# A change to a kernel

A Trainium2 kernel in Tile for eight cores. Each change is traced through the code before it is run; then its result is given, and at the end why.

## The inputs

From the reference program:

~~~python
kernel_name = 'mk_macaron_d1_jaxref_r8_a9ba8a'
_drawn_inputs = setup_float32
def setup_float32(seed: int=0):
    np.random.seed(seed)
    _w = jnp.asarray
    def _L0_attn_setup():
        import jax, jax.numpy as jnp
        import numpy as np
        NUM_HEADS = 16
        key = jax.random.key(0)
        x = jax.random.normal(key, (4, 256, 128), dtype=jnp.float32)
        return {'x': x}
    _L0_attn_in = _L0_attn_setup()
    def _L0_ffn_setup():
        import jax, jax.numpy as jnp
        import numpy as np
        D_MODEL = 128
        NUM_EXPERTS = 8
        TOP_K = 2
        B, S = (4, 256)
        key = jax.random.key(0)
        ks = jax.random.split(key, 7)
        scale_in = 1.0 / np.sqrt(D_MODEL)
        scale_hid = 1.0 / np.sqrt(2 * D_MODEL)
        return {'x': jax.random.normal(ks[0], (B, S, D_MODEL), dtype=jnp.float32), 'Wg': jax.random.normal(ks[1], (D_MODEL, NUM_EXPERTS), dtype=jnp.float32) * scale_in, 'bg': jnp.zeros((NUM_EXPERTS,), dtype=jnp.float32), 'W1': jax.random.normal(ks[2], (NUM_EXPERTS, D_MODEL, 2 * D_MODEL), dtype=jnp.float32) * scale_in, 'b1': jnp.zeros((NUM_EXPERTS, 2 * D_MODEL), dtype=jnp.float32), 'W2': jax.random.normal(ks[3], (NUM_EXPERTS, 2 * D_MODEL, D_MODEL), dtype=jnp.float32) * scale_hid, 'b2': jnp.zeros((NUM_EXPERTS, D_MODEL), dtype=jnp.float32)}
    _L0_ffn_in = _L0_ffn_setup()
    _d = {'L0_attn_x': _L0_attn_in['x'], 'L0_ffn_Wg': _L0_ffn_in['Wg'], 'L0_ffn_bg': _L0_ffn_in['bg'], 'L0_ffn_W1': _L0_ffn_in['W1'], 'L0_ffn_b1': _L0_ffn_in['b1'], 'L0_ffn_W2': _L0_ffn_in['W2'], 'L0_ffn_b2': _L0_ffn_in['b2']}
    _x0 = _d['L0_attn_x']
    _d['L0_attn_x'] = jax.random.normal(jax.random.fold_in(jax.random.key(0), 1), (16, 512, 128), dtype=_x0.dtype)
    del _x0
    return _d
def setup_float32(seed=0):
    import zlib
    import numpy as np
    out = dict(_drawn_inputs(seed))
    spreads = {'L0_ffn_bg': (0.0, 0.1), 'L0_ffn_b1': (0.0, 0.1), 'L0_ffn_b2': (0.0, 0.1)}
    factors = {}
    for name, (base, spread) in spreads.items():
        noise = np.random.default_rng([zlib.crc32(name.encode()), seed]).standard_normal(out[name].shape)
        drawn = base * np.exp(spread * noise) if base else spread * noise
        out[name] = jnp.asarray(drawn.astype(out[name].dtype))
    for name, factor in factors.items():
        out[name] = (out[name] * factor).astype(out[name].dtype)
    return out
def setup_inputs():
    return {k: jnp.asarray(v).astype(jnp.bfloat16) for k, v in setup_float32(0).items()}
~~~

## The kernel

This version passes the check below.

~~~python
import numpy as np
import ml_dtypes
import concourse.bass as bass
from concourse import mybir
BF = mybir.dt.bfloat16
F32 = mybir.dt.float32
AF = mybir.ActivationFunctionType
OP = mybir.AluOpType
AX = mybir.AxisListType
P = 128
NE = 8
NH = 16
SHIFT = 40.0
GUARD = 72.0
WARM = 30
def input_shard_spec():
    return {"L0_attn_x": (("core_a", "core_b", "hbm"), None, None)}
def _constants():
    ident = np.eye(P, dtype=np.float32)
    center = np.eye(P, dtype=np.float32)
    center[P - 1, :] = -1.0
    center[:, P - 1] = 0.0
    mean = np.full((P, P), -1.0 / 512.0, dtype=np.float32)
    last = np.zeros((P, P), dtype=np.float32)
    last[0, P - 1] = 1.0
    d = np.arange(P) % 32
    cols = np.zeros((P, 2), dtype=np.float32)
    cols[:, 0] = np.where(d < 8, GUARD / 0.5, 0.0)
    cols[:, 1] = d == 9
    return np.concatenate([ident, center, mean, last, cols], axis=1).astype(ml_dtypes.bfloat16)
def kernel(tc, ins, outs):
    nc = tc.nc
    x_in, out = ins["L0_attn_x"], outs[0]
    cst_dram = nc.inline_tensor(_constants(), name="cst")
    NCST = P * 4 + 2
    import contextlib
    with contextlib.ExitStack() as es:
        es.enter_context(tc.block(schedule_with_timeline_sim=True))
        cp = es.enter_context(tc.sbuf_pool(name="const", bufs=1))
        wk = es.enter_context(tc.sbuf_pool(name="work", bufs=2))
        sm = es.enter_context(tc.sbuf_pool(name="small", bufs=4))
        ep = es.enter_context(tc.sbuf_pool(name="e", bufs=1))
        ps_z = es.enter_context(tc.psum_pool(name="ps_z", bufs=2))
        ps_f = es.enter_context(tc.psum_pool(name="ps_f", bufs=1))
        ps_m = es.enter_context(tc.psum_pool(name="ps_m", bufs=1))
        dp = es.enter_context(tc.tile_pool(name="dram", bufs=2, space=bass.MemoryType.DRAM))
        sc_es = contextlib.ExitStack()
        ps_sc = sc_es.enter_context(tc.psum_pool(name="ps_sc", bufs=2))
        x0 = cp.tile([P, 4, P], BF, name="x0")
        nc.sync.dma_start(out=x0[:], in_=x_in[0, :, :].rearrange("(p k) d -> p k d", k=4))
        wgr = cp.tile([P, NE], BF, name="wgr")
        nc.sync.dma_start(out=wgr[:], in_=ins["L0_ffn_Wg"][:, :])
        x1in = cp.tile([P, 4, P], BF, name="x1in")
        nc.sync.dma_start(out=x1in[:], in_=x_in[1, :, :].rearrange("(p k) d -> p k d", k=4))
        bgr = cp.tile([1, NE], BF, name="bgr")
        nc.sync.dma_start(out=bgr[:], in_=ins["L0_ffn_bg"][:].rearrange("(o e) -> o e", o=1))
        cst = cp.tile([P, NCST], BF, name="cst")
        nc.scalar.dma_start(out=cst[:], in_=cst_dram[:, :])
        b1r = cp.tile([1, NE * 256], BF, name="b1r")
        nc.scalar.dma_start(out=b1r[:], in_=ins["L0_ffn_b1"][:, :].rearrange("(o e) h -> o (e h)", o=1))
        w1 = cp.tile([P, NE, 256], BF, name="w1")
        for q in range(2):
            nc.scalar.dma_start(out=w1[:, 4 * q : 4 * q + 4, :], in_=ins["L0_ffn_W1"][4 * q : 4 * q + 4, :, :].rearrange("e d h -> d e h"))
        b2 = cp.tile([P, P], BF, name="b2")
        nc.vector.memset(b2[:], 0.0)
        nc.sync.dma_start(out=b2[0:NE, :], in_=ins["L0_ffn_b2"][:, :])
        w2 = cp.tile([P, NE, 2, P], BF, name="w2")
        nc.sync.dma_start(out=w2[:], in_=ins["L0_ffn_W2"][:, :, :].rearrange("e (p c) d -> p e (c d)", c=2))
        xs_in = [x0, x1in]
        eps = cp.tile([P, 1], F32, name="eps")
        nc.vector.memset(eps[:], 1e-5)
        nshift = cp.tile([P, 1], F32, name="nshift")
        nc.vector.memset(nshift[:], -SHIFT)
        mhalf = cp.tile([P, 4, 1], F32, name="mhalf")
        nc.gpsimd.memset(mhalf[:], -0.5)
        ident = cst[:, 0:P]
        center = cst[:, P : 2 * P]
        ones = cst[:, 2 * P : 3 * P]
        lastrow = cst[0:1, 3 * P : 4 * P]
        gcols = cp.tile([P, 2], F32, name="gcols")
        nc.gpsimd.tensor_copy(gcols[:], cst[:, 4 * P : 4 * P + 2])
        hot = cp.tile([P, 1], BF, name="hot")
        nc.gpsimd.memset(hot[:], 1.0)
        ident32 = cp.tile([P, P], F32, name="ident32")
        nc.scalar.copy(ident32[:], ident)
        nc.scalar.preload_act_table_set("natural_log_exp_and_others")
        xa_s, cx_s = [], []
        for i in range(3):
            v = cp.tile([P, 4, P], F32, name=f"xa{i}")
            nc.gpsimd.memset(v[:, :, P - 1 : P], 1.0)
            xa_s.append(v)
            v = cp.tile([P, 4, P], BF, name=f"cx{i}")
            nc.gpsimd.memset(v[:], 0.0)
            cx_s.append(v)
        turn = [0]
        warm = cp.tile([P, 256], BF, name="warm")
        nc.vector.memset(warm[:], 0.0)
        def warm_up(n):
            w = ps_z.tile([P, 256], F32, tag="z", name="w")
            for _ in range(n):
                nc.tensor.matmul(w[:], lhsT=warm[:, 0:P], rhs=warm[:, 0:256], start=True, stop=True)
        def fill(n):
            w = ps_z.tile([P, 512], F32, tag="z", name="w")
            for _ in range(n):
                nc.tensor.matmul(w[:], lhsT=warm[:, 0:P], rhs=cst[:, 0:512], start=True, stop=True)
        wg = cp.tile([P, 2, NE], BF, name="wg")
        def prep_wg():
            t = ps_f.tile([P, NE], F32, tag="f", name="t")
            nc.tensor.matmul(t[:], lhsT=center, rhs=wgr[:], start=True, stop=False)
            nc.tensor.matmul(t[:], lhsT=lastrow, rhs=bgr[:], start=False, stop=True)
            nc.vector.tensor_copy(wg[:, 0, :], t[:])
            nc.vector.tensor_tensor(wg[:, 1, :], t[:], wg[:, 0, :], OP.subtract)
        w1c = cp.tile([P, NE, 2, P], BF, name="w1c")
        def prep_w1():
            for q in range(2):
                t = ps_sc.tile([P, 2, 512], F32, tag="sc", name="t")
                for i in range(2):
                    qq = 2 * q + i
                    nc.tensor.matmul(t[:, i, :], lhsT=center, rhs=w1[:, 2 * qq : 2 * qq + 2, :], start=True, stop=False)
                    nc.tensor.matmul(t[:, i, :], lhsT=lastrow, rhs=b1r[:, qq * 512 : qq * 512 + 512], start=False, stop=True)
                for i in range(2):
                    src = t[:, i, :].rearrange("q (e p c) -> q e c p", c=2, e=2)
                    dst = w1c[:, 4 * q + 2 * i : 4 * q + 2 * i + 2, :, :]
                    nc.scalar.copy(dst, src)
        xm = []
        va = cp.tile([P, 8, 4, 4, 32], BF, name="va")
        xhT = cp.tile([P, 8, 512], BF, name="xhT")
        mus = cp.tile([P, 8], F32, name="mus")
        over = cp.tile([P, 2], BF, name="over")
        def prep_attn_tiles():
            for g in range(4):
                nc.gpsimd.memset(va[:, 2 * g : 2 * g + 2], 0.0)
                nc.gpsimd.memset(va[:, 2 * g : 2 * g + 2, :, :, 8:9], 1.0)
            v = cp.tile([P, 4, 4, 512], BF, name="xm")
            for g in range(4):
                nc.gpsimd.memset(v[:, g], 0.0)
            xm.append(v)
        x1 = [cp.tile([P, 4, P], F32, name=f"x1_{b}") for b in range(2)]
        x2 = [cp.tile([P, 4, P], F32, name=f"x2_{b}") for b in range(2)]
        xo = [cp.tile([P, 4, P], BF, name=f"xo_{b}") for b in range(2)]
        def ln_stats(src, nk, pool_pow=False):
            st = sm.tile([P, nk, 6], F32, tag="st", name="st")
            mv = sm.tile([P, nk, 2], F32, tag="mv", name="mv")
            for k in range(nk):
                nc.vector.bn_stats(st[:, k, :], src[:, k, :])
            for k in range(nk):
                nc.vector.bn_aggr(mv[:, k, :], st[:, k, :])
            rs = sm.tile([P, nk, 1], F32, tag="rs", name="rs")
            if pool_pow:
                nc.gpsimd.tensor_scalar(out=rs[:], in0=mv[:, :, 1:2], scalar1=1e-5, scalar2=None, op0=OP.add)
                nc.gpsimd.tensor_tensor(rs[:], rs[:], mhalf[:, 0:nk, :], OP.pow)
            else:
                nc.scalar.activation(rs[:], mv[:, :, 1:2], AF.Ln, bias=eps[:])
                nc.scalar.activation(rs[:], rs[:], AF.Exp, scale=-0.5)
            return mv, rs
        def ffn_prep(src, tagp, busy=False, bcast=0):
            pool, tag = tagp
            nk = src.shape[1]
            N = nk * P
            mv, rs = ln_stats(src, nk, busy)
            i = turn[0] % 3
            turn[0] += 1
            xa, cx = xa_s[i], cx_s[i]
            for k in range(nk):
                nc.vector.tensor_scalar(out=xa[:, k, 0 : P - 1], in0=src[:, k, 0 : P - 1], scalar1=mv[:, k, 0:1], scalar2=rs[:, k, :], op0=OP.subtract, op1=OP.mult)
            pt = pool.tile([P, N], F32, tag=tag, name="pt")
            for k in range(nk):
                nc.tensor.transpose(pt[:, k * P : k * P + P], xa[:, k, :], ident32[:])
            xT = wk.tile([P, N], BF, tag="xT", name="xT", bufs=4)
            if busy:
                nc.vector.tensor_copy(xT[:], pt[:])
            else:
                nc.scalar.copy(xT[:], pt[:])
            xl = wk.tile([P, N], BF, tag="xl", name="xl")
            nc.vector.tensor_tensor(xl[:], pt[:], xT[:], OP.subtract)
            p = [xT]
            yield p
            lg = pool.tile([P, nk, NE], F32, tag=tag, name="lg")
            for k in range(nk):
                ks = slice(k * P, k * P + P)
                nc.tensor.matmul(lg[:, k, :], lhsT=xT[:, ks], rhs=wg[:, 0, :], start=True, stop=False)
                nc.tensor.matmul(lg[:, k, :], lhsT=xT[:, ks], rhs=wg[:, 1, :], start=False, stop=False)
                nc.tensor.matmul(lg[:, k, :], lhsT=xl[:, ks], rhs=wg[:, 0, :], start=False, stop=True)
            m8 = sm.tile([P, nk, 8], F32, tag="m8", name="m8")
            for k in range(nk):
                nc.vector.max(m8[:, k, :], lg[:, k, :])
            d = sm.tile([P, nk, NE], F32, tag="d", name="d")
            nc.vector.tensor_tensor(d[:], lg[:], m8[:, :, 0:1].to_broadcast([P, nk, NE]), OP.subtract)
            mk = sm.tile([P, nk, NE], F32, tag="mk", name="mk")
            nc.vector.tensor_tensor(mk[:], lg[:], m8[:, :, 1:2].to_broadcast([P, nk, NE]), OP.is_ge)
            ex = sm.tile([P, nk, NE], F32, tag="ex", name="ex")
            nc.scalar.activation(ex[:], d[:], AF.Exp)
            ew = sm.tile([P, nk, NE], F32, tag="ew", name="ew")
            nc.vector.tensor_tensor(ew[:], ex[:], mk[:], OP.mult)
            s = sm.tile([P, nk, 1], F32, tag="s", name="s")
            nc.vector.reduce_sum(s[:], ew[:], axis=AX.X)
            r = sm.tile([P, nk, 1], F32, tag="r", name="r")
            nc.vector.reciprocal(r[:], s[:])
            c32 = wk.tile([P, nk, NE], F32, tag="c32", name="c32", bufs=4)
            nc.vector.scalar_tensor_tensor(out=c32[:], in0=ew[:], scalar=0.5, in1=r[:].to_broadcast([P, nk, NE]), op0=OP.mult, op1=OP.mult)
            nc.vector.tensor_copy(cx[:, 0:nk, 0:NE], c32[:])
            p.extend([cx, c32])
            yield p
            ct = pool.tile([P, N], BF, tag=tag, name="ct")
            for k in range(nk):
                nc.tensor.transpose(ct[:, k * P : k * P + P], cx[:, k, :], ident)
            combT = wk.tile([P, N], BF, tag="combT", name="combT", bufs=4)
            nc.vector.tensor_copy(combT[:], ct[:])
            cb_all = None
            if bcast:
                cd = dp.tile([bcast, N], BF, tag="cd", name="cd")
                nc.gpsimd.dma_start(out=cd[:], in_=combT[NE - bcast : NE, :])
                cb_all = wk.tile([P, bcast, N], BF, tag="cball", name="cball", bufs=1)
                nc.gpsimd.dma_start(out=cb_all[:], in_=cd[:].rearrange("(o e) n -> o (e n)", o=1).to_broadcast([P, bcast * N]))
            p.extend([combT, cb_all])
            yield p
        class Ffn:
            def __init__(self, src, dst, prep, ytag, how, split=False):
                self.src, self.dst, self.prep, self.ytag, self.how = src, dst, prep, ytag, how
                self.nk = src.shape[1]
                self.split = split
                self.N = self.nk * P
                self.y = self.acc = None
                self.h = {}
                self.xe = {}
            def second(self, out_t, h, e, first, last):
                for k in range(self.nk):
                    for c in range(2):
                        nc.tensor.matmul(out_t[:, k, :], lhsT=h[:, c, k * P : k * P + P], rhs=w2[:, e, c, :], start=(first and c == 0), stop=(last and c == 1), skip_group_check=True)
            def z(self, e, zt, wide, eng, cs=(0, 1)):
                N, nk, how = self.N, self.nk, self.how[e]
                if 0 in cs:
                    self.cb(e)
                    self.h[e] = wk.tile([P, 2, N], BF, tag="h", name="h", bufs=4)
                xe, h = self.xe[e], self.h[e]
                w = 2 if wide else 1
                for c0 in range(0, 2, w):
                    if c0 not in cs:
                        continue
                    z = zt[0].tile([P, w, N], F32, tag=zt[1], name="z", bufs=2)
                    for c in range(w):
                        nc.tensor.matmul(z[:, c, :], lhsT=w1c[:, e, c0 + c, :], rhs=xe[:], start=True, stop=True)
                    hs = h[:, c0 : c0 + w, :]
                    if how == "s":
                        cbs = self.prep[4][:, e - NE + self.prep[4].shape[1], :]
                        nc.vector.scalar_tensor_tensor(out=hs, in0=z[:], scalar=0.0, in1=cbs.unsqueeze(1).to_broadcast([P, w, N]), op0=OP.max, op1=OP.mult)
                    elif eng == "v":
                        nc.vector.tensor_scalar(out=hs, in0=z[:], scalar1=0.0, scalar2=None, op0=OP.max)
                    else:
                        nc.scalar.activation(hs, z[:], AF.Relu)
            def cb(self, e):
                if e in self.xe:
                    return
                N, nk, how = self.N, self.nk, self.how[e]
                xe = self.prep[0]
                if how == "p":
                    cx = self.prep[1]
                    cb = ps_z.tile([P, N], BF, tag="z", name="cb")
                    for k in range(nk):
                        nc.tensor.transpose(cb[:, k * P : k * P + P], cx[:, k, e : e + 1].to_broadcast([P, P]), ident)
                    xt = xe
                    xe = wk.tile([P, N], BF, tag="xse", name="xse", bufs=6)
                    nc.vector.tensor_tensor(xe[:], xt[:], cb[:], OP.mult)
                self.xe[e] = xe
            def s(self, e, yt=None):
                yt = yt or (ps_z, "z")
                nk, how, h = self.nk, self.how[e], self.h.pop(e)
                if how == "a":
                    if self.acc is None:
                        self.acc = wk.tile([P, nk, P], F32, tag="acc", name="acc")
                    ye = yt[0].tile([P, nk, P], F32, tag=yt[1], name="ye")
                    self.second(ye, h, e, True, True)
                    for k in range(nk):
                        nc.vector.scalar_tensor_tensor(
                            out=self.acc[:, k, :], in0=ye[:, k, :], scalar=self.prep[2][:, k, e : e + 1],
                            in1=(self.src if e == 0 else self.acc)[:, k, :], op0=OP.mult, op1=OP.add)
                    return
                if self.y is None:
                    self.y = self.ytag[0].tile([P, nk, P], F32, tag=self.ytag[1], name="y")
                    combT = self.prep[3]
                    for k in range(nk):
                        nc.tensor.matmul(self.y[:, k, :], lhsT=combT[:, k * P : k * P + P], rhs=b2[:], start=(k == 0), stop=False, skip_group_check=True)
                self.second(self.y, h, e, False, e == NE - 1)
                if e == NE - 1 and self.split:
                    for k in range(self.nk):
                        nc.vector.tensor_tensor(self.dst[:, k, :], self.y[:, k, :], (self.src if self.acc is None else self.acc)[:, k, :], OP.add)
                elif e == NE - 1:
                    nc.vector.tensor_tensor(self.dst, self.y[:], self.src if self.acc is None else self.acc[:], OP.add)
        def attn_prep(b, tagp, tagq):
            pool, tag = tagp
            mv, rs = ln_stats(x1[b], 4, True)
            v = va[:, 4 * b : 4 * b + 4]
            for k in range(4):
                nc.vector.tensor_scalar(
                    out=v[:, :, k, :, 0:8], in0=x1[b][:, k, :].rearrange("p (g r d) -> p g r d", g=4, d=8),
                    scalar1=mv[:, k, 0:1], scalar2=rs[:, k, :], op0=OP.subtract, op1=OP.mult)
            sq = sm.tile([P, 4, 4, 4, 8], F32, tag="sq", name="sq", bufs=2)
            for k in range(4):
                nc.gpsimd.tensor_tensor(sq[:, :, k], v[:, :, k, :, 0:8], v[:, :, k, :, 0:8], OP.mult)
            mu = tagq[0].tile([P, 4], F32, tag=tagq[1], name="mu")
            for g in range(4):
                for k in range(4):
                    nc.tensor.matmul(mu[:, g : g + 1], lhsT=v[:, g, k].rearrange("p r c -> p (r c)"), rhs=ones[:, 0:1], start=(k == 0), stop=(k == 3))
            nc.vector.tensor_copy(mus[:, 4 * b : 4 * b + 4], mu[:])
            for gg in range(2):
                yield xhT
                pt = (tagp, tagq)[gg][0].tile([P, 2, 512], BF, tag=(tagp, tagq)[gg][1], name="pt")
                for g in range(2):
                    for k in range(4):
                        nc.tensor.transpose(pt[:, g, k * P : k * P + P], v[:, 2 * gg + g, k].rearrange("p r c -> p (r c)"), ident)
                for g in range(2):
                    gi = 4 * b + 2 * gg + g
                    nc.vector.tensor_scalar(out=xhT[:, gi, :], in0=pt[:, g, :], scalar1=mus[:, gi : gi + 1], scalar2=None, op0=OP.add)
            guard(b, sq)
            guard_mean(b)
            yield xhT
        def attn_prep0():
            mv, rs = ln_stats(x1[0], 4)
            yield 0
            v = va[:, 0:4]
            sq = sm.tile([P, 4, 4, 4, 8], F32, tag="sq", name="sq", bufs=2)
            for k in range(4):
                nc.vector.tensor_scalar(
                    out=v[:, :, k, :, 0:8], in0=x1[0][:, k, :].rearrange("p (g r d) -> p g r d", g=4, d=8),
                    scalar1=mv[:, k, 0:1], scalar2=rs[:, k, :], op0=OP.subtract, op1=OP.mult)
                nc.gpsimd.tensor_tensor(sq[:, :, k], v[:, :, k, :, 0:8], v[:, :, k, :, 0:8], OP.mult)
            n2 = sm.tile([P, 68], F32, tag="n2", name="n2", bufs=2)
            n2v = n2[:, 0:64].rearrange("p (g k r) -> p g k r", g=4, k=4)
            def norms(k0, k1):
                for k in range(k0, k1):
                    nc.vector.reduce_sum(n2v[:, :, k, :], sq[:, :, k], axis=AX.X)
            mu = ps_z.tile([P, 4], F32, tag="z", name="mu")
            for g in range(4):
                for k in range(4):
                    nc.tensor.matmul(mu[:, g : g + 1], lhsT=v[:, g, k].rearrange("p r c -> p (r c)"), rhs=ones[:, 0:1], start=(k == 0), stop=(k == 3))
            norms(0, 2)
            nc.vector.tensor_copy(mus[:, 0:4], mu[:])
            nc.vector.scalar_tensor_tensor(out=n2[:, 64:68], in0=mus[:, 0:4], scalar=gcols[:, 0:1], in1=mus[:, 0:4], op0=OP.mult, op1=OP.mult)
            norms(2, 4)
            top = sm.tile([P, 1], F32, tag="top", name="top", bufs=2)
            pts = []
            for gg in range(2):
                pool, tag = ((ps_m, "m"), (ps_z, "z"))[gg]
                pt = pool.tile([P, 2, 512], BF, tag=tag, name="pt")
                for g in range(2):
                    for k in range(4):
                        nc.tensor.transpose(pt[:, g, k * P : k * P + P], v[:, 2 * gg + g, k].rearrange("p r c -> p (r c)"), ident)
                pts.append(pt)
            for g in range(4):
                nc.vector.tensor_scalar(out=xhT[:, g, :], in0=pts[g // 2][:, g % 2, :], scalar1=mus[:, g : g + 1], scalar2=None, op0=OP.add)
                if g == 0:
                    nc.vector.reduce_max(top[:], n2[:], axis=AX.X)
                    yield 1
                    nc.vector.tensor_scalar(out=over[:, 0:1], in0=top[:], scalar1=GUARD, scalar2=None, op0=OP.is_gt)
                if g == 1:
                    yield 2
            yield 3
        n2s, flag = [], []
        def guard(b, sq):
            n2 = sm.tile([P, 68], F32, tag="n2", name="n2", bufs=2)
            nc.vector.reduce_sum(n2[:, 0:64], sq[:].rearrange("p g k r d -> p (g k r) d"), axis=AX.X)
            n2s.append(n2)
        def guard_mean(b):
            n2 = n2s[0]
            mb = mus[:, 4 * b : 4 * b + 4]
            nc.vector.scalar_tensor_tensor(out=n2[:, 64:68], in0=mb, scalar=gcols[:, 0:1], in1=mb, op0=OP.mult, op1=OP.mult)
            top = sm.tile([P, 1], F32, tag="top", name="top", bufs=2)
            nc.vector.reduce_max(top[:], n2[:], axis=AX.X)
            nc.vector.tensor_scalar(out=over[:, b : b + 1], in0=top[:], scalar1=GUARD, scalar2=None, op0=OP.is_gt)
        bias0 = cp.tile([P, 1], F32, name="bias0")
        def hold(tagp):
            t = tagp[0].tile([P, 1], F32, tag=tagp[1], name="t")
            nc.tensor.matmul(t[:], lhsT=ones, rhs=over[:, 0:1], start=True, stop=True)
            nc.vector.tensor_scalar(out=bias0[:], in0=t[:], scalar1=1e30, scalar2=-SHIFT, op0=OP.mult, op1=OP.add)
        def guard_flag(tagp):
            cnt = tagp[0].tile([1, 1], F32, tag=tagp[1], name="cnt")
            for b in range(2):
                nc.tensor.matmul(cnt[:], lhsT=over[:, b : b + 1], rhs=hot[:], start=(b == 0), stop=(b == 1))
            fl = cp.tile([1, 1], mybir.dt.int32, name="fl")
            nc.vector.tensor_copy(fl[:], cnt[:])
            flag.append(fl)
        def true_max():
            rv = nc.values_load(flag[0][0:1, 0:1], min_val=0, max_val=2 * P,
                                skip_runtime_bounds_check_because="a count of partitions, only compared with zero")
            with tc.If(rv > 0, preferred_fallthrough_block=False):
                sa = ep.tile([P, 8, 4, 4, 8], F32, tag="sa", name="sa")
                xq = ep.tile([P, 512], BF, tag="xq", name="xq")
                xi = ep.tile([P, 512], BF, tag="xi", name="xi")
                vi = ep.tile([P, 4, 4, 32], BF, tag="vi", name="vi")
                mi = sm.tile([P, 1], F32, tag="mi", name="mi", bufs=1)
                ex = ep.tile([P, 4, 512], BF, tag="sex", name="ex")
                po = ep.tile([P, 512], F32, tag="po", name="po")
                ai = sm.tile([P, 4, 4, 8], F32, tag="ai", name="ai", bufs=1)
                mx = sm.tile([P, 4, 4], F32, tag="mx", name="mx", bufs=1)
                rd = sm.tile([P, 4, 4, 1], F32, tag="srd", name="srd", bufs=1)
                with tc.For_i(0, 8, 1) as i:
                    nc.vector.tensor_copy(vi[:], va[:, bass.ds(i, 1)].squeeze(1))
                    nc.vector.tensor_copy(xi[:], xhT[:, bass.ds(i, 1), :].squeeze(1))
                    nc.vector.tensor_copy(mi[:], mus[:, bass.ds(i, 1)])
                    for r in range(4):
                        rows = slice(32 * r, 32 * r + 32)
                        for I in range(0, 4, 2):
                            sc = ps_sc.tile([P, 2, 512], F32, tag="sc", name="sc")
                            for j in range(2):
                                nc.tensor.matmul(sc[:, j, :], lhsT=xi[rows, (I + j) * P : (I + j) * P + P], rhs=xi[rows, :], start=True, stop=True)
                            nc.vector.reduce_max(mx[:, I : I + 2, r], sc[:], axis=AX.X)
                    nc.vector.tensor_scalar(out=vi[:, :, :, 9], in0=mx[:], scalar1=-1.0, scalar2=None, op0=OP.mult)
                    nc.vector.tensor_scalar(out=xi[:], in0=xi[:], scalar1=gcols[:, 1:2], scalar2=None, op0=OP.add)
                    pt = ps_m.tile([P, 512], BF, tag="m", name="pt")
                    for k in range(4):
                        nc.tensor.transpose(pt[:, k * P : k * P + P], vi[:, k].rearrange("p r c -> p (r c)"), ident)
                    nc.vector.tensor_scalar(out=xq[:], in0=pt[:], scalar1=mi[:], scalar2=None, op0=OP.add)
                    pv = ps_z.tile([P, 512], F32, tag="z", name="pv")
                    for r in range(4):
                        rows = slice(32 * r, 32 * r + 32)
                        for J in range(0, 4, 2):
                            sc = ps_sc.tile([P, 2, 512], F32, tag="sc", name="sc")
                            for j in range(2):
                                nc.tensor.matmul(sc[:, j, :], lhsT=xi[rows, (J + j) * P : (J + j) * P + P], rhs=xq[rows, :], start=True, stop=True)
                            nc.scalar.activation(ex[:, J : J + 2, :], sc[:], AF.Exp)
                        for j in range(4):
                            nc.tensor.matmul(pv[rows, :], lhsT=vi[:, j, r, :], rhs=ex[:, j, :], start=(j == 0), stop=(j == 3), skip_group_check=True)
                    nc.vector.tensor_copy(po[:], pv[:])
                    pt = ps_m.tile([P, 4, 4, 32], F32, tag="m", name="pt")
                    for k in range(4):
                        nc.tensor.transpose(pt[:, k].rearrange("p r c -> p (r c)"), po[:, k * P : k * P + P], ident32[:])
                    nc.vector.reciprocal(rd[:], pt[:, :, :, 8:9])
                    nc.vector.tensor_tensor(ai[:], pt[:, :, :, 0:8], rd[:].to_broadcast([P, 4, 4, 8]), OP.mult)
                    nc.vector.tensor_copy(sa[:, bass.ds(i, 1)].squeeze(1), ai[:])
                for b in range(2):
                    for k in range(4):
                        dst = x1[b][:, k, :].rearrange("p (g r d) -> p g r d", g=4, d=8)
                        nc.vector.tensor_tensor(dst, sa[:, 4 * b : 4 * b + 4, k], dst, OP.add)
                nc.vector.tensor_copy(x2[0][:, 3, :], x1[0][:, 3, :])
                nc.vector.memset(va[:, :, :, :, 0:8], 0.0)
                nc.vector.memset(xhT[:], 0.0)
        def mask(b, k0, k1):
            for r in range(4):
                rows = slice(32 * r, 32 * r + 32)
                nc.gpsimd.tensor_copy(xm[0][rows, :, r, k0 * P : k1 * P], xhT[rows, 4 * b : 4 * b + 4, k0 * P : k1 * P])
        def score(sc_ap, b, h, J, n0, n1, full):
            g, r = h // 4, 32 * (h % 4)
            xh = xhT[:, 4 * b : 4 * b + 4]
            if full:
                nc.tensor.matmul(sc_ap, lhsT=xm[0][:, g, h % 4, J * P : J * P + P], rhs=xh[:, g, n0 * P : n1 * P], start=True, stop=True)
            else:
                nc.tensor.matmul(sc_ap, lhsT=xh[r : r + 32, g, J * P : J * P + P], rhs=xh[r : r + 32, g, n0 * P : n1 * P], start=True, stop=True)
        def attn(b, res, rt):
            a3 = ep.tile([P, 4, 4, 4, P], BF, tag="a3", name="a3", bufs=2)
            a20 = [ep.tile([P, 4, 4, P], BF, tag=f"a20_{g}", name="a20") for g in range(4)]
            a1 = ep.tile([P, 4, 2, 4, P], BF, tag="a1", name="a1")
            t3 = ep.tile([P, 4, 3, 4, P], BF, tag="t3", name="t3")
            t2 = ep.tile([P, 4, 2, 4, P], BF, tag="t2", name="t2")
            t1 = ep.tile([P, 4, 1, 4, P], BF, tag="t1", name="t1")
            bias = bias0 if b == 0 else nshift
            def blk(J, I, h):
                g, r = h // 4, h % 4
                u, v = 2 * (g // 2) + r // 2, 2 * (r % 2) + g % 2
                if J == 3:
                    return a3[:, g, I, r, :]
                if J == 2 and I <= 2:
                    return a20[g][:, I, r, :]
                if J == 0 and I == 0:
                    return a20[g][:, 3, r, :]
                if J == 1 and I <= 1:
                    return a1[:, u, I, v, :]
                if I == 3:
                    return t3[:, g, J, r, :]
                if I == 2:
                    return t2[:, g, J, r, :]
                return t1[:, u, 0, v, :]
            res.append(blk)
            for u in range(NH // 2):
                sc = ps_sc.tile([P, 2, 4, P], F32, tag="sc", name="sc")
                for q in range(2):
                    score(sc[:, q, :, :], b, 2 * u + q, 3, 0, 4, u >= rt)
                if b == 0 and u == 0:
                    hold(Z)
                g, r = u // 2, 2 * (u % 2)
                nc.scalar.activation(a3[:, g, :, r : r + 2, :].rearrange("p i h c -> p h i c"), sc[:], AF.Exp, bias=bias[:])
                if u % 2 == 1:
                    nc.sync.dma_start_transpose(out=t3[:, g].rearrange("p i h c -> p (i h) c"), in_=a3[:, g, 0:3].rearrange("p i h c -> p (i h c)"))
                yield u
            for u in range(NH // 2):
                sc = ps_sc.tile([P, 2, 4, P], F32, tag="sc", name="sc")
                for q in range(2):
                    score(sc[:, q, 0:3, :], b, 2 * u + q, 2, 0, 3, True)
                    score(sc[:, q, 3, :], b, 2 * u + q, 0, 0, 1, True)
                g, r = u // 2, 2 * (u % 2)
                nc.scalar.activation(a20[g][:, :, r : r + 2, :].rearrange("p i h c -> p h i c"), sc[:], AF.Exp, bias=bias[:])
                if u % 2 == 1:
                    nc.sync.dma_start_transpose(out=t2[:, g].rearrange("p i h c -> p (i h) c"), in_=a20[g][:, 0:2].rearrange("p i h c -> p (i h c)"))
                yield u
            for u in range(NH // 4):
                sc = ps_sc.tile([P, 4, 2, P], F32, tag="sc", name="sc")
                hb = (u // 2) * 8 + (u % 2) * 2
                for gg in range(2):
                    for q in range(2):
                        score(sc[:, 2 * q + gg, :, :], b, hb + 4 * gg + q, 1, 0, 2, True)
                nc.scalar.activation(a1[:, u].rearrange("p i h c -> p h i c"), sc[:], AF.Exp, bias=bias[:])
                nc.sync.dma_start_transpose(out=t1[:, u].rearrange("p i h c -> p (i h) c"), in_=a1[:, u, 0].rearrange("p h c -> p (h c)"))
                yield u
        def attn_pv(b, blk, I, tagp):
            pv = tagp[0].tile([P, NH, 16], F32, tag=tagp[1], name="pv")
            for q in range(4):
                for h in range(4 * q, 4 * q + 4):
                    for j in range(4):
                        nc.tensor.matmul(pv[:, h, 0:9], lhsT=blk(j, I, h), rhs=va[:, 4 * b + h // 4, j, h % 4, 0:9], start=(j == 0), stop=(j == 3))
                if q < 3:
                    yield q
            rd = sm.tile([P, NH, 1], F32, tag="rd", name="rd")
            if b == 0:
                nc.vector.tensor_scalar(out=rd[:], in0=pv[:, :, 8:9], scalar1=1e-30, scalar2=None, op0=OP.max)
                nc.vector.reciprocal(rd[:], rd[:])
            else:
                nc.vector.reciprocal(rd[:], pv[:, :, 8:9])
            at = sm.tile([P, NH, 8], F32, tag="at", name="at")
            nc.vector.tensor_tensor(at[:], pv[:, :, 0:8], rd[:].to_broadcast([P, NH, 8]), OP.mult)
            nc.vector.tensor_tensor(x2[b][:, I, :], at[:].rearrange("p h d -> p (h d)"), x1[b][:, I, :], OP.add)
            yield 3
        def gather(every, b, k0, k1):
            n = (k1 - k0) * P
            src = xo[b][:, k0:k1, :].rearrange("p k d -> p (k d)")
            dst = every[:, :, b, k0 * P : k1 * P]
            with tc.collective(replica_groups=[list(range(8))], shared_outs=[dst], sems=1) as cc:
                (recv,) = cc.sems
                inc = cc.remote_dma_broadcast_einops(dst, src, remote_sem=recv, repeat="R p f -> S p R f")
                cc.wait_inc(recv, inc, acquire=[dst])
            nc.sync.dma_start(out=out[:, :, :].rearrange("(r b) (p k) d -> p b r k d", b=2, k=4)[:, b, :, k0:k1, :], in_=dst)
        F, M, Z, SC = (ps_f, "f"), (ps_m, "m"), (ps_z, "z"), (ps_sc, "sc")
        hp = tc.high_priority
        def run(g, n=99):
            r = None
            for _ in range(n):
                v = next(g, None)
                if v is None:
                    return r
                r = v
            return r
        def hrun(g, n=99):
            with hp():
                return run(g, n)
        p0, p1 = ffn_prep(xs_in[0][:], M), ffn_prep(xs_in[1][:], F, bcast=3)
        f = Ffn(xs_in[0][:], x1[0][:], run(p0, 1), M, "aapppppp", split=True)
        prep_wg()
        prep_w1()
        warm_up(WARM)
        blks = []
        with tc.manual_schedule(engines={mybir.EngineType.PE}):
            hrun(p0, 1)
            f.z(0, SC, False, "a")
            f.z(1, SC, True, "a")
            f1 = Ffn(xs_in[1][:], x1[1][:], run(p1, 1), F, "pppppsss")
            with hp():
                f.cb(2)
                f.cb(3)
            f.s(0, M)
            f.s(1, SC)
            f.z(2, SC, True, "a")
            hrun(p0, 1)
            run(p1, 1)
            f.cb(4)
            for e in range(3, NE):
                f.z(e, SC, True, "a")
                f.s(e - 1)
                if e + 2 < NE:
                    f.cb(e + 2)
                if e == 5:
                    run(p1, 1)
                if e == 6:
                    f1.cb(0)
            f1.cb(1)
            f1.cb(2)
            f.s(7)
            prep_attn_tiles()
        with tc.manual_schedule(engines={mybir.EngineType.PE, mybir.EngineType.Activation, mybir.EngineType.DVE}):
            f1.z(0, SC, True, "a")
            f1.z(1, SC, True, "a")
            pa = attn_prep0()
            run(pa, 1)
            f1.cb(3)
            f1.s(0)
            f1.z(2, SC, True, "a")
            f1.cb(4)
            f1.s(1)
            f1.z(3, SC, True, "a")
            run(pa, 1)
            f1.z(4, SC, True, "a")
            at = attn(0, blks, 4)
            run(pa, 1)
            run(at, 1)
            run(pa)
            f1.s(2)
            mask(0, 3, 4)
            mask(0, 0, 3)
        with tc.manual_schedule(engines={mybir.EngineType.PE}):
            pa = attn_prep(1, F, F)
            for u in range(20):
                if u > 0:
                    run(at, 1)
                for e, c in {1: [(5, 0)], 2: [(5, 1), (6, 0)], 3: [(6, 1)], 4: [(7, 0), (7, 1)]}.get(u, []):
                    f1.z(e, Z, False, "v", (c,))
                if 1 <= u < 6:
                    f1.s(2 + u)
                if u in (8, 9):
                    fill(1)
                if 10 <= u < 13:
                    hrun(pa, 1)
                if u == 11:
                    pv3 = attn_pv(0, blks[0], 3, M)
                if 11 <= u < 15:
                    hrun(pv3, 1)
                if u == 15:
                    pv2 = attn_pv(0, blks[0], 2, F)
                if u in (15, 16, 18):
                    hrun(pv2, 1)
                if u == 17:
                    guard_flag(M)
            fill(2)
        true_max()
        with tc.manual_schedule(engines={mybir.EngineType.PE}):
            mask(1, 3, 4)
            mask(1, 0, 3)
            at = attn(1, blks, 2)
            pv0, pv1, pv3 = attn_pv(0, blks[0], 0, F), attn_pv(0, blks[0], 1, F), None
            for u in range(20):
                run(at, 1)
                if u == 0:
                    fill(4)
                if u == 1:
                    hrun(pv2, 1)
                if 2 <= u < 6:
                    hrun(pv0, 1)
                if u in (7, 9, 11, 12):
                    hrun(pv1, 1)
                if u == 7:
                    pc = ffn_prep(x2[0][:, 2:4, :], M, busy=True)
                    fc = Ffn(x2[0][:, 2:4, :], xo[0][:, 2:4, :], hrun(pc, 1), M, "aapppppp")
                if u == 8:
                    fc.z(0, Z, True, "v")
                if u == 9:
                    hrun(pc, 1)
                    fc.z(1, Z, True, "v")
                if u == 11:
                    fc.s(0, M)
                if u == 12:
                    fc.cb(2)
                if u == 13:
                    fc.s(1, M)
                    fc.z(2, Z, True, "v")
                if u == 14:
                    hrun(pc, 1)
                    fc.cb(3)
                    pv3 = attn_pv(1, blks[1], 3, F)
                if u in (14, 16, 18):
                    hrun(pv3, 1)
                if u in (15, 17, 19):
                    e = (u - 11) // 2
                    fc.s(e)
                    fc.z(e + 1, Z, True, "v")
                    fc.cb(e + 2)
                if u == 18:
                    pd = ffn_prep(x2[0][:, 0:2, :], Z, busy=True)
                    fd = Ffn(x2[0][:, 0:2, :], xo[0][:, 0:2, :], hrun(pd, 1), None, "aapppppp")
            sc_es.close()
            ps_t = es.enter_context(tc.psum_pool(name="ps_t", bufs=1))
            A, B, ZZ = (ps_t, "pa"), (ps_t, "pb"), (ps_t, "zz")
            fd.ytag = A
            pa = ffn_prep(x2[1][:, 2:4, :], B)
            pb = ffn_prep(x2[1][:, 0:2, :], A)
            pvs = [pv3, None] + [g for I in (2, 0, 1) for g in [attn_pv(1, blks[1], I, F)] * 4 + [None] * 2]
            seq = [(fc, 5), (fc, 6), (fc, 7)] + [(fd, e) for e in range(NE)]
            i = 0
            while i < len(seq):
                for _ in range(2):
                    g = pvs.pop(0) if pvs else None
                    if g:
                        hrun(g, 1)
                if i == 0 or i == 4:
                    hrun(pd, 1)
                if i == 6:
                    fa = Ffn(x2[1][:, 2:4, :], xo[1][:, 2:4, :], hrun(pa, 1), B, "aapppppp")
                    seq += [(fa, e) for e in range(NE)]
                if i == 7 or i == 11:
                    hrun(pa, 1)
                if i == 13:
                    fb = Ffn(x2[1][:, 0:2, :], xo[1][:, 0:2, :], hrun(pb, 1), A, "aapppppp")
                    seq += [(fb, e) for e in range(NE)]
                if i == 14 or i == 18:
                    hrun(pb, 1)
                g, e = seq[i]
                if i + 2 < len(seq):
                    seq[i + 2][0].cb(seq[i + 2][1])
                if i + 1 < len(seq):
                    seq[i + 1][0].z(seq[i + 1][1], ZZ, True, "a")
                g.s(e)
                i += 1
        every = ep.tile([P, 8, 2, 512], BF, tag="a3", name="every", bufs=2)
        gather(every, 0, 0, 4)
        gather(every, 1, 2, 4)
        gather(every, 1, 0, 2)
~~~

## The check

Each version is built for the chip and then run in the instruction-level simulator with its race detector on. The run must end, and the outputs must be finite and agree with the reference within bounds. A version can fail by a data race, a semaphore race, a deadlock, NaN or inf, wrong values, a read of memory that it has not written, or a refusal by the build. The simulator fills memory that was never written with NaN and refuses most reads of bytes that still belong to an earlier tile. Tile gives a tile its slot at its first write; tiles of one tag take their slots in the order in which the code first writes them, while other ready work may be reordered; a deadlock over slots is found when the kernel is built.

## Change 1, to the kernel above

~~~diff
--- before.py
+++ after.py
@@ -598,24 +598,24 @@
             for u in range(20):
                 if u > 0:
                     run(at, 1)
-                for e, c in {1: [(5, 0)], 2: [(5, 1), (6, 0)], 3: [(6, 1)], 4: [(7, 0), (7, 1)]}.get(u, []):
-                    f1.z(e, Z, False, "v", (c,))
-                if 1 <= u < 6:
-                    f1.s(2 + u)
-                if u in (8, 9):
+                if u in (2, 4, 6):
+                    f1.z(4 + u // 2, Z, False, "v")
+                if u in (1, 3, 5, 7, 8):
+                    f1.s({1: 3, 3: 4, 5: 5, 7: 6, 8: 7}[u])
+                if u == 9:
                     fill(1)
-                if 10 <= u < 13:
+                if 14 <= u < 17:
                     hrun(pa, 1)
-                if u == 11:
+                if u == 10:
                     pv3 = attn_pv(0, blks[0], 3, M)
-                if 11 <= u < 15:
+                if 10 <= u < 14:
                     hrun(pv3, 1)
-                if u == 15:
+                if u == 17:
                     pv2 = attn_pv(0, blks[0], 2, F)
-                if u in (15, 16, 18):
+                if u >= 17:
                     hrun(pv2, 1)
-                if u == 17:
-                    guard_flag(M)
+                if u == 18:
+                    guard_flag(Z)
             fill(2)
         true_max()
         with tc.manual_schedule(engines={mybir.EngineType.PE}):
~~~

### Trace

**Step 1, the hunk, line by line.** There is one hunk, inside the second PE-manual block (attention of batch 0, `for u in range(20)`).
- (a) `f1.z` for experts 5 to 7 moves from single chunks at u=1..4 to both chunks at u=2, 4, 6. Buffers: tag "z" of `ps_z` (2 slots), tag "h" (4 slots).
- (b) `f1.s` moves from u=1..5 to u=1, 3, 5, 7, 8. It accumulates in `f1.y`, tag "f" of `ps_f` (1 slot).
- (c) `fill(1)` runs at u=9 only. Tag "z".
- (d) `hrun(pa, 1)` moves from u=10..12 to 14..16. Tag "f".
- (e) `pv3` moves from u=11..14 to 10..13. Tag "m" (1 slot).
- (f) `pv2` moves from u=15, 16, 18 to u=17, 18, 19. Tag "f".
- (g) `guard_flag` moves from u=17 on M to u=18 on Z.

**Step 2, expert numbers in (a) and (b).** `4 + u // 2` gives 5 at u=2, 6 at u=4 and 7 at u=6. The dictionary gives s(3) at 1, s(4) at 3, s(5) at 5, s(6) at 7 and s(7) at 8. The block before already ran z(0..4) and s(0..2). Every expert therefore gets one z and one s, and `self.h.pop(e)` always finds its entry: z(5) at 2 precedes s(5) at 5, z(6) at 4 precedes s(6) at 7, z(7) at 6 precedes s(7) at 8. Expert 7 still comes last, so `stop` and the addition into `x1[1]` stay with `e == NE - 1`.

**Step 3, the z call without `cs`.** The default `cs=(0, 1)` with `wide=False` gives w=1 and c0=0, 1. Each trip takes a `[P, 1, 512]` F32 tile, which is 2048 bytes, one bank. `0 in cs` allocates `h[e]` once, and both halves are written by `scalar_tensor_tensor` because `how` is "s" for 5 to 7 ("pppppsss"). The index `e - NE + 3` gives 0, 1, 2 of `cb_all`, which has three rows. That is in range, and both halves exist before `second` reads `h[:, c, ...]`.

**Step 4, can tag "h" run out?** There are four slots. At u=1, h3 and h4 are live, and s(3) retires h3. h5 takes the slot of h1 (s(1) ran in the earlier block), h6 that of h2 (s(2), likewise), h7 that of h3 (s(3), u=1). Each needed release lies earlier in PE order than the z matmuls in question. No cycle forms.

**Step 5, can tag "z" jam?** The code order of first writes is: z5 twice, z6 twice, z7 twice, the fill at u=9, `cnt` at u=18, then the fill after the loop. The z tiles are drained by the vector `scalar_tensor_tensor`, whose only other need is the h slot settled above and `cb_all`, produced long before. The `fill` tile has no reader beyond PE itself. At u=18 nothing else holds a z slot for longer than one drain, so `cnt` gets one. The following `fill(2)` can use the other slot, or wait on `nc.vector.tensor_copy(fl[:], cnt[:])`, which waits on nothing later in PE order.

**Step 6, the single slot of "f".** The question is whether y, mu, the pt tiles and pv2 overlap. `f1.y` was first written at s(0) and is last read by the `tensor_tensor` of s(7) at u=8. Then `mu` is written at u=14 and copied to `mus`; pt of gg=0 is written at u=15 and drained by two `tensor_scalar`; pt of gg=1 at u=16, likewise; `pv` of pv2 at u=17. Each tile's readers depend only on PE work already issued. pv2 keeps the slot through u=19 and into the next block, where `if u == 1: hrun(pv2, 1)` closes it, before pv0 asks for "f" at u=2. In between, `true_max` uses "m", "z" and "sc" only. The slot chain closes.

**Step 7, step counts of the generators.** `attn_prep` yields before gg=0, before gg=1 and after `guard_mean`, so three calls at 14, 15, 16 finish it. The last call writes `over[:, 1:2]`. `attn_pv` yields 0, 1, 2 and 3: pv3 gets four calls at 10..13 and is complete; pv2 gets three at 17, 18, 19, and its fourth stays at u=1 of the next block. Both counts match what later code expects.

**Step 8, the data read by pv3, one step earlier.** `run(at, 1)` once before the loop was attention step 0, so loop index u runs step u. For I=3, `blk` gives `a3[:, g, 3, r]` and `t3[:, g, J, r]` for J=0..2. `a3` is written in steps 0..7, with the transposes to `t3` at steps 1, 3, 5, 7. At u=10 all four are already traced, so the reads become waits on the DMA. `va[:, 0:4]` comes from `attn_prep0`, its ones column from `prep_attn_tiles`. Tag "m" was last held by `pts[0]`, drained in the block before.

**Step 9, the data read by pv2.** For I=2: `a3[:, g, 2, r]`, `a20[g][:, 2, r]`, and `t2[:, g, 0..1, r]`. Steps 8..15 write `a20` and `t2`; u=17 lies after them. Nothing is read before it is written.

**Step 10, x1[1] and pa.** `ln_stats(x1[1], 4, True)` is traced at u=14, after the write at u=8. The later start keeps the gap, and `mask(1, ...)` in the next block still follows u=16, where the last `xhT[:, 6:8]` is written. Attention of batch 0 reads only `xhT[:, 0:4]`, so the writes into 4..7 touch none of its operands.

**Step 11, guard_flag on Z.** It reads `over[:, 0:1]` (written in `attn_prep0`) and `over[:, 1:2]` (u=16), both before u=18. The two matmuls use start at b=0 and stop at b=1 into one `[1, 1]` tile. The Trainium skill's PSUM page says `first_mm` clears the bits of a whole bank and quadrant; between the two come no other matmuls, and the bank belongs to `cnt` alone. pv2's open work sits in the "f" bank. `flag` is filled before `true_max()` reads `flag[0]`.

**Step 12, PSUM accumulation of y over a longer span.** y now stays open from s(0) to u=8. The clear at `start=(k == 0)` happened at its first matmul; in u=1..8 no other tile uses the "f" bank, as step 6 shows. pv3 starts only at u=10, in "m". Nothing clears y's bits midway.

**Step 13, memory for the next attention.** `t3` has one buffer; attn(1) first writes it at u=1 of the next block, and its reader pv3 is finished at u=13. `a20` and `t2` are rewritten only from step 8 on, after pv2 and pv0; pv1's chain at 7..12 uses the unchanged lines.

**Step 14, forecast.** The change reorders work; every producer stays ahead of its consumer, and the one-slot tags retire in code order. The riskiest new access is `cnt` in "z" at u=18 reading `over[:, 1:2]`; it is closed by `14 <= u < 17`, which runs `guard_mean` at u=16. A pass is forecast.

Verdict before the run: it passes the check (chance of passing: 93 in 100).

### Result

The version passed the check.

## Why change 1 passed

A near version deadlocked:

~~~text
concourse.bass_interp.DeadlockException: Deadlock detected!
Tile pt_1180 (needed by I-1120, BassTileConditionalBlock from kernel.py::385) is waiting for a slot of tag 'm' of pool 'ps_m' (bufs=1); all of that tag's slots are held by pv_1041.
If the tiles on a line above must be live at the same time, raise bufs= for their tag or give some of them another tag.
Core 0, ins I-1257, InstTensorCopy from kernel.py::440 deadlocked waiting for instruction I-1254, InstMemset from kernel.py::436 to complete in instruction I-1257
Core 0, ins I-1258, InstTensorCopy from kernel.py::440 deadlocked waiting for instruction I-1254, InstMemset from kernel.py::436 to complete in instruction I-1258
[cut]
~~~

From that version to this one:

~~~diff
--- before.py
+++ after.py
@@ -612,5 +612,5 @@
                     hrun(pv3, 1)
                 if u == 17:
-                    pv2 = attn_pv(0, blks[0], 2, M)
+                    pv2 = attn_pv(0, blks[0], 2, F)
                 if u >= 17:
                     hrun(pv2, 1)
~~~

The weak place is `pv2`, left open across `true_max()`. It is created at u=17 and gets three of its four steps at u=17, 18 and 19; the fourth, which reads `pv` out into `rd` and `at`, comes after `true_max()`, at `if u == 1: hrun(pv2, 1)` of the next block. Its tile therefore holds its slot throughout `true_max()`.

Inside the `tc.If`, `true_max` takes `pt = ps_m.tile(...)` under tag "m", which has one slot, besides "z" and "sc". It never asks for "f". With `pv2 = attn_pv(0, blks[0], 2, F)` the held slot is one the block does not need, and `pv0` first asks for "f" at u=2, after the fourth step.

The near version put `pv2` on M. Its message says this: `pt_1180`, needed by the `BassTileConditionalBlock`, waits for tag 'm' of 'ps_m' (bufs=1), held by `pv_1041`. That tile is released only after its fourth step, whose matmuls read `va`, which the block rewrites, so the block can never start. The blocked `InstTensorCopy` lines that wait for an `InstMemset` are likely `mask(1, ...)` behind the `memset` of `xhT`.

The deciding rule, one slot held until its last reader, comes from the code and the message. The near version gave no program; nothing of this was run on a chip.

The trace in hindsight. Step 6 decided it: it listed "m", "z" and "sc" as the tags of `true_max`, followed `pv2` on "f" past that block, and found its last step at u=1, before `pv0` at u=2. Step 7 supplied the count behind it: three calls at 17, 18, 19 and a fourth left over. The pass agrees with the slot chains of steps 4 to 6 and with `cnt` on "z" in step 11. Step 14 named `cnt` as the riskiest access, though the near version broke on the tag of `pv2`, which step 6 had closed. No step rested on left-out lines.

To carry over. When a change moves a generator's steps or its PSUM tag, find which tiles are still open when a `tc.If` block begins, and check that no single-slot tag from which the block takes a new tile is held by a tile whose last reader has to come after it.
